# A change to a kernel

A Trainium2 kernel in Tile. Each change is traced through the code before it is run; then its result is given, and at the end why.

## The inputs

From the reference program:

~~~python
kernel_name = 'mk_adaln_d2_jaxref_r8_933be4'
~~~

The reference program's inputs, by name, type and shape:

~~~text
L0_attn_x: float32 [4, 1024, 128]
L0_attn_Wq: float32 [128, 128]
L0_attn_bq: float32 [128]
L0_attn_Wk: float32 [128, 128]
L0_attn_bk: float32 [128]
L0_attn_Wv: float32 [128, 128]
L0_attn_bv: float32 [128]
L0_attn_Wo: float32 [128, 128]
L0_attn_bo: float32 [128]
L0_ffn_gate_w: float32 [16, 128]
L0_ffn_gate_bias: float32 [16]
L0_ffn_w1: float32 [16, 64, 128]
L0_ffn_w2: float32 [16, 128, 64]
L0_ffn_w3: float32 [16, 64, 128]
L0_ffn_ws1: float32 [64, 128]
L0_ffn_ws2: float32 [128, 64]
L0_ffn_ws3: float32 [64, 128]
L0_c: float32 [4, 128]
L0_wmod: float32 [128, 768]
L1_attn_w_qkv: float32 [384, 128]
L1_attn_w_out: float32 [128, 128]
L1_ffn_wqkv: float32 [2, 128, 1536]
L1_ffn_q_scale: float32 [2, 64]
L1_ffn_k_scale: float32 [2, 64]
L1_ffn_wo: float32 [2, 512, 128]
L1_ffn_ln_g: float32 [2, 128]
L1_ffn_ln_b: float32 [2, 128]
L1_ffn_w1: float32 [2, 128, 682]
L1_ffn_b1: float32 [2, 682]
L1_ffn_w2: float32 [2, 341, 128]
L1_ffn_b2: float32 [2, 128]
L1_c: float32 [4, 128]
L1_wmod: float32 [128, 768]
~~~

## The kernel

This version passes the check below. Parts that the changes do not touch are left out, as marked.

~~~python
from contextlib import ExitStack
import numpy as np
import concourse.bass as bass
import concourse.tile as tile
from concourse import mybir
from concourse._compat import with_exitstack
from concourse.masks import make_identity
F32 = mybir.dt.float32
BF16 = mybir.dt.bfloat16
AF = mybir.ActivationFunctionType
ALU = mybir.AluOpType
AX = mybir.AxisListType
PSUM = bass.MemoryType.PSUM
P = 128
B, N, D = 4, 1024, 128
NT = N // P
BLK = 512
NB = N // BLK
NEG = -1.0e30
H0 = 16
E, INTER, TOPK, NG, TOPG = 16, 64, 4, 4, 2
PREFIX = 16
HEADS, DH, DEPTH = 8, 64, 2
HID = 341
CH = (128, 128, 85)
V_BO, V_LG, V_LB, V_B1, V_B2, V_END = 0, 1, 3, 5, 17, 19
C1_END = 1360
R_BQ, R_BV, R_GB, R_QK, R_END = 0, 128, 256, 272, 272 + 2 * 2 * DH
@with_exitstack
def adaln_blocks(ctx: ExitStack, tc: tile.TileContext, a: dict, out: bass.AP):
    nc = tc.nc
    pe, act, dve, pool = nc.tensor, nc.scalar, nc.vector, nc.gpsimd
    cp = ctx.enter_context(tc.tile_pool(name="const", bufs=1))
    res = ctx.enter_context(tc.tile_pool(name="res", bufs=1))
    def const(name, shape, dtype=F32):
        return cp.tile(shape, dtype, tag=name, name=name)
    def const0(name, shape):
        return c0.tile(shape, F32, tag=name, name=name)
    def bc(ap, shape):
        return ap.unsqueeze(len(ap.shape)).to_broadcast(shape)
    hp = ctx.enter_context(tc.tile_pool(name="hT", bufs=1))
    both = ctx.enter_context(ExitStack())
    pre = both.enter_context(tc.tile_pool(name="pre", bufs=1, side="right"))
    ctx0 = ctx.enter_context(ExitStack())
    c0 = ctx0.enter_context(tc.tile_pool(name="const0", bufs=1))
    xp = ctx0.enter_context(tc.tile_pool(name="xin", bufs=4))
    xin = []
    def load_x(b):
        t = xp.tile([P, NT, D], F32, tag="xin", name=f"xin{b}")
        nc.sync.dma_start(out=t, in_=a["x"][b * N : (b + 1) * N, :].rearrange("(t p) d -> p t d", p=P))
        xin.append(t)
# ... lines 52 to 60 left out
    cols = const("cols", [P, V_END])
# ... lines 62 to 69 left out
    ident = const("ident", [P, P])
# ... lines 71 to 73 left out
    nhalf = const("nhalf", [P, 4])
    pool.memset(nhalf, -0.5)
    xT = [res.tile([P, N], F32, tag=f"xT{b}", name=f"xT{b}") for b in range(B)]
    mods = []
    with tc.tile_pool(name="modps", bufs=2, space=PSUM) as mp:
        sc = const("sc", [P, 2, B])
        act.activation(sc, cT, AF.Silu)
        for blk in range(2):
            ps = mp.tile([P, 6, B], F32, tag="mod", name=f"modps{blk}")
# ... lines 83 to 88 left out
            for j in (2, 5):
                sgn = cp.tile([P, B], F32, tag=f"sgn{blk}{j}", name=f"sgn{blk}{j}")
                dve.tensor_scalar(sgn, m[:, j, :], 0.0, 2.0, ALU.is_ge, ALU.mult)
                mag = cp.tile([P, B], F32, tag=f"mag{blk}{j}", name=f"mag{blk}{j}")
                dve.tensor_scalar(mag, m[:, j, :], -1.0, None, ALU.mult)
                dve.tensor_tensor(mag, mag, m[:, j, :], ALU.max)
                dve.tensor_scalar(mag, mag, 0.25, None, ALU.max)
                dve.scalar_tensor_tensor(m[:, j, :], sgn, -1.0, mag, ALU.add, ALU.mult)
            mods.append(m)
    def ln_in(tp, src, wp, name):
        if src is not None:
            for i in range(4):
                pe.transpose(tp[:, i, :], src[:, i * P : (i + 1) * P], ident)
        st = wp.tile([P, 4, 6], F32, tag="st", name=f"st_{name}")
        mv = wp.tile([P, 4, 2], F32, tag="mv", name=f"mv_{name}")
        for i in range(4):
            dve.bn_stats(st[:, i, :], tp[:, i, :])
        for i in range(4):
            dve.bn_aggr(mv[:, i, :], st[:, i, :])
        xh = wp.tile([P, 4, D], F32, tag="xh", name=f"xh_{name}")
        dve.tensor_tensor(xh, tp, mv[:, :, 0:1].to_broadcast([P, 4, D]), ALU.subtract)
        rv = wp.tile([P, 4, 1], F32, tag="rv", name=f"rv_{name}")
        pool.tensor_scalar(rv, mv[:, :, 1:2], 1e-5, None, ALU.add)
        pool.tensor_tensor(rv, rv, nhalf[:, 0:4].unsqueeze(2), ALU.pow)
        pool.tensor_tensor(xh, xh, rv.to_broadcast([P, 4, D]), ALU.mult)
        return xh
    def ln_out(tq, xh, dst, scale, bias):
        for i in range(4):
            pe.transpose(tq[:, i * P : (i + 1) * P], xh[:, i, :], ident)
        act.activation(dst, tq, AF.Identity, bias=bias, scale=scale)
    m = mods[0]
    hT = [hp.tile([P, N], F32, tag=f"hT{b}", name=f"hT{b}") for b in range(B)]
    wgate = const0("wgate", [P, E])
    nc.sync.dma_start(out=wgate, in_=a["wgate"])
    tri = const0("tri", [P, NG * NG])
    nc.sync.dma_start(out=tri, in_=a["tri"].partition_broadcast(P))
    w1 = const0("w1", [P, E * INTER])
    nc.sync.dma_start(out=w1, in_=a["w1"])
    w3 = const0("w3", [P, E * INTER])
    nc.sync.dma_start(out=w3, in_=a["w3"])
# ... lines 129 to 143 left out
    with tc.tile_pool(name="mkp", bufs=1) as wp:
        mk32 = wp.tile([P, 2 * P + 64], F32, tag="mk32", name="mk32")
        nc.sync.dma_start(out=mk32, in_=a["masks"])
        dve.tensor_copy(mk, mk32)
        c32 = wp.tile([P, C1_END], F32, tag="c32", name="c32")
# ... lines 149 to 157 left out
    KB = 32
    W3 = 3 * KB
    NC = N // KB
    NG8 = B * NT
    hm32, hm64 = hx[:, 0:32], hx[:, 32:96]
    ps = both.enter_context(tc.tile_pool(name="ps", bufs=1, space=PSUM))
    kept1 = {}
    odd = []
    def of(b):
        return odd[0] if b % 2 else pre
    def queries(b, k):
        s = slice(k * BLK, (k + 1) * BLK)
        if k == 0:
            kept1[b, "q"] = of(b).tile([P, N], F32, tag="q", name=f"q1_{b}")
        qp = ps.tile([P, BLK], F32, tag="m", name=f"qp_{b}_{k}")
        pe.matmul(qp, lhsT=wqkv1[:, 0, :], rhs=hT[b][:, s], start=True, stop=True)
        act.activation(kept1[b, "q"][:, s], qp, AF.Copy, scale=scale1)
    def keys(b, k):
        s = slice(k * BLK, (k + 1) * BLK)
        if k == 0:
            kept1[b, "kx"] = of(b).tile([P, NC, 4, KB], F32, tag="kx", name=f"kx_{b}")
            kept1[b, "kg"] = of(b).tile([P, H0, PREFIX], F32, tag="kg", name=f"kg_{b}")
            kept1[b, "nmt"] = of(b).tile([P, N + 2 * KB], BF16, tag="nmt", name=f"nmt_{b}")
            pool.memset(kept1[b, "nmt"][:, N:], 0.0)
        kx, kg = kept1[b, "kx"], kept1[b, "kg"]
        kp = ps.tile([P, BLK], F32, tag="m", name=f"kp_{b}_{k}")
        pe.matmul(kp, lhsT=wqkv1[:, 1, :], rhs=hT[b][:, s], start=True, stop=True)
        kt = pre.tile([P, BLK], F32, tag="k", name=f"k1_{b}_{k}", bufs=2)
# ... lines 186 to 196 left out
    def prefix_values(b):
        hr = pre.tile([P, 8, PREFIX], F32, tag="hrg", name=f"hrg_{b}", bufs=2)
        pool.tensor_copy(hr, hT[b][:, 0:PREFIX].unsqueeze(1).to_broadcast([P, 8, PREFIX]))
        vp = ps.tile([P, D], F32, tag="m", name=f"vgp_{b}")
        pe.matmul(vp, lhsT=hr.rearrange("p h k -> p (h k)"), rhs=wqkv1[:, 2, :], start=True, stop=True)
        vg = pre.tile([P, 2, 64], F32, tag="vg", name=f"vg_{b}", bufs=2)
        dve.tensor_tensor(vg, vp.rearrange("p (g c) -> p g c", g=2), hm64.unsqueeze(1).to_broadcast([P, 2, 64]), ALU.mult)
        kept1[b, "vg"] = vg
    def scores(b, t):
        nt = f"{b}_{t}"
        q1, kx, kg = kept1[b, "q"], kept1[b, "kx"], kept1[b, "kg"]
        S = [ps.tile([P, 512], F32, tag="s", name=f"s_{nt}_{j}", bufs=4) for j in range(4)]
# ... lines 209 to 226 left out
        mx = pre.tile([P, H0], F32, tag="mx", name=f"mx_{nt}", bufs=3)
        for j in range(4):
            dve.tensor_reduce(mx[:, 4 * j : 4 * j + 4], sv[j], AX.X, ALU.max, negate=True)
        nm = pre.tile([P, 4, 2, H0], BF16, tag="nm", name=f"nm_{nt}", bufs=3)
# ... lines 231 to 234 left out
    def maxima(b, t):
        nm, S = kept1[b, t, "nm"]
        tp = S[:, 448:512].bitcast(BF16)
        pe.transpose(tp, nm.rearrange("p r l h -> p (r l h)"), identb)
        act.copy(kept1[b, "nmt"][:, t * P : (t + 1) * P], tp)
# ... lines 240 to 242 left out
    with (
        tc.tile_pool(name="b0d", bufs=2, space=bass.MemoryType.DRAM) as dr,
        tc.tile_pool(name="b0c", bufs=1) as wc,
        tc.tile_pool(name="b0r", bufs=1) as wr,
        tc.tile_pool(name="b0b", bufs=2) as wb,
        tc.tile_pool(name="b0", bufs=3) as wp,
        tc.manual_schedule(engines={mybir.EngineType.PE}),
    ):
        kept = {}
        def mid(name, shape=(P, BLK)):
            return ps.tile(list(shape), F32, tag="t", name=name, bufs=2)
        def blk(k):
            return slice(k * BLK, (k + 1) * BLK)
        def norm0(b, k):
            kept[b, k, "xh"] = ln_in(xin[b][:, 4 * k : 4 * k + 4, :], None, wp, f"h0_{b}_{k}")
        def features(b, k):
            tp = mid(f"xtr_{b}_{k}")
            for i in range(4):
                pe.transpose(tp[:, i * P : (i + 1) * P], xin[b][:, 4 * k + i, :], ident)
            act.copy(xT[b][:, blk(k)], tp)
        def norm_in(b, k, nm):
            kept[b, k, "xh"] = ln_in(mid(f"in_{nm}_{b}_{k}", (P, 4, D)), xT[b][:, blk(k)], wp, f"{nm}_{b}_{k}")
        def norm_out(b, k, nm, mm, jscale, jbias):
            ln_out(mid(f"out_{nm}_{b}_{k}"), kept.pop((b, k, "xh")), hT[b][:, blk(k)], mm[:, jscale, b : b + 1], mm[:, jbias, b : b + 1])
        def qv(b, k, half):
            nm = f"{b}_{k}"
            if half == 0:
                q = kept[b, k, "q"] = wp.tile([P, 4, D], F32, tag="q", name=f"q_{nm}")
                v = kept[b, k, "v"] = wp.tile([P, 4, D + 1], F32, tag="v", name=f"v_{nm}")
# ... lines 272 to 283 left out
            red = wp.tile([P, 4 * H0], F32, tag="red", name=f"red_{nm}")
# ... lines 285 to 287 left out
            sm = wp.tile([P, 4 * H0], F32, tag="sm", name=f"sm_{nm}")
# ... lines 289 to 291 left out
            ek = kept[b, k, "ek"] = wp.tile([P, 4, D], F32, tag="ek", bufs=2, name=f"ek_{nm}")
            act.activation(ek, q, AF.Exp)
        def context(b, k):
            if k == 0:
                kept[b, "qT"] = wb.tile([P, N], F32, tag="qT", name=f"qT0_{b}")
                kept[b, "ctx"] = ps.tile([P, D + 1], F32, tag="m", name=f"ctx_{b}")
# ... lines 298 to 306 left out
            rs = wp.tile([P, 1], F32, tag="rs", name=f"rs_{b}")
            dve.reciprocal(rs, cps[:, D : D + 1])
            cx = kept[b, "cx"] = wp.tile([P, H0, 8], F32, tag="cx", name=f"cx_{b}")
            dve.tensor_scalar(cx, cps[:, 0:D].rearrange("p (h e) -> p h e", e=8), rs, s_attn, ALU.mult, ALU.mult)
            dve.tensor_tensor(cx, cx, bc(hm16, [P, H0, 8]), ALU.mult)
        def turn_context(b):
            tp = mid(f"cxtr_{b}")
            pe.transpose(tp[:, 0:P], kept[b, "cx"].rearrange("p h e -> p (h e)"), ident)
            kept[b, "cxT"] = wp.tile([P, D], F32, tag="cxT", name=f"cxT_{b}")
            act.copy(kept[b, "cxT"], tp[:, 0:P])
        def join_context(b):
            mps = mid(f"mps_{b}")
            pe.matmul(mps[:, 0:D], lhsT=kept[b, "cxT"], rhs=wo0, start=True, stop=True)
            kept[b, "mo"] = wp.tile([P, D], F32, tag="mo", name=f"mo_{b}")
            act.copy(kept[b, "mo"], mps[:, 0:D])
        def attended(b, k):
            ops = mid(f"o0_{b}_{k}")
            pe.matmul(ops, lhsT=kept[b, "mo"], rhs=kept[b, "qT"][:, blk(k)], start=True, stop=True)
            og = wp.tile([P, BLK], F32, tag="og", bufs=2, name=f"og_{b}_{k}")
            act.activation(og, ops, AF.Identity, bias=gabo[:, b : b + 1], scale=m[:, 2, b : b + 1])
            pool.tensor_tensor(xT[b][:, blk(k)], xT[b][:, blk(k)], og, ALU.add)
        def group_rank(gm, nm):
            shape = [P, NT, NG, NG]
            own, other = gm.unsqueeze(3).to_broadcast(shape), gm.unsqueeze(2).to_broadcast(shape)
            eq, gt = wr.tile(shape, F32, tag="geq", name=f"geq_{nm}"), wr.tile(shape, F32, tag="ggt", name=f"ggt_{nm}")
# ... lines 332 to 337 left out
            r = wr.tile([P, NT, NG], F32, tag="rank", name=f"rank_{nm}")
            dve.tensor_reduce(r, gt, AX.X, ALU.add)
            return r
        run_ = [wr.tile([P, NT, 8 + E], F32, tag=f"run{i}", name=f"run{i}") for i in range(3)]
        for x in run_:
            pool.memset(x[:, :, 0:8], 0.0)
        def route(b):
# ... lines 345 to 347 left out
            so = wr.tile([P, NT, E], F32, tag="so", name=f"so_{b}")
            act.activation(so, lg, AF.Sigmoid)
            sb = wr.tile([P, NT, E], F32, tag="sb", name=f"sb_{b}")
            dve.tensor_tensor(sb, so, rows[:, R_GB : R_GB + E].unsqueeze(1).to_broadcast([P, NT, E]), ALU.add)
            gm = wr.tile([P, NT, NG], F32, tag="gm", name=f"gm_{b}")
# ... lines 353 to 355 left out
            pen = wr.tile([P, NT, NG], F32, tag="pen", name=f"pen_{b}")
# ... lines 357 to 361 left out
            top = wr.tile([P, NT, 8], F32, tag="top", name=f"top_{b}")
# ... lines 363 to 368 left out
            n = wr.tile([P, NT, 1], F32, tag="above", name=f"above_{b}")
# ... lines 370 to 375 left out
            cb = kept[b, "comb"] = wr.tile([P, NT, E], F32, tag="comb", name=f"comb{b}", bufs=2)
            dve.tensor_tensor(cb, sb, so, ALU.mult)
        def spread(b, k):
            tp = mid(f"combtr_{b}_{k}")
            for i in range(4):
                pe.transpose(tp[0:E, i * P : (i + 1) * P], kept[b, "comb"][:, 4 * k + i, :], ident)
            ct = wb.tile([E, BLK], F32, tag="ct", name=f"ct_{b}_{k}")
            act.copy(ct, tp[0:E, :])
            cd = dr.tile([E, BLK], F32, tag="cd", name=f"cd_{b}_{k}")
            nc.sync.dma_start(out=cd, in_=ct)
            cw = kept[b, k, "cw"] = wc.tile([P, E // 2, BLK], F32, tag="cw", name=f"cw_{b}_{k}", bufs=2)
            for e in range(E):
                j = e % 2 * INTER
                nc.sync.dma_start(out=cw[j : j + INTER, e // 2, :], in_=cd[e : e + 1, :].partition_broadcast(INTER))
        def shared_hidden(b):
            hh = []
            for i in range(2):
                h = ps.tile([P, BLK], F32, tag="s", name=f"hs{i}_{b}", bufs=4)
                for k in range(NB):
                    pe.matmul(h[k * INTER : (k + 1) * INTER, :], lhsT=ws13[:, i, :], rhs=hT[b][:, blk(k)], start=True, stop=True)
                hh.append(h)
            u = wp.tile([P, BLK], F32, tag="u", name=f"us_{b}")
            act.activation(u, hh[0], AF.Silu)
            g = kept[b, "gs"] = wb.tile([P, BLK], F32, tag="gs", name=f"gs_{b}")
            dve.tensor_tensor(g, u, hh[1], ALU.mult)
        def hidden(b, k, c):
            nm = f"{b}_{k}_{c}"
            hh = []
            for w in (w1, w3):
                h = ps.tile([P, BLK], F32, tag="s", name=f"h_{nm}", bufs=4)
                pe.matmul(h, lhsT=w[:, c * P : (c + 1) * P], rhs=hT[b][:, blk(k)], start=True, stop=True)
                hh.append(h)
            u = wp.tile([P, BLK], F32, tag="u", name=f"u_{nm}")
            act.activation(u, hh[0], AF.Silu)
            pool.tensor_tensor(u, u, kept[b, k, "cw"][:, c, :], ALU.mult)
            g = kept[b, k, c, "g"] = wp.tile([P, BLK], F32, tag="g", name=f"g_{nm}")
            dve.tensor_tensor(g, u, hh[1], ALU.mult)
        def mixed(b, k, c):
            if c == 0:
                kept[b, "y"] = ps.tile([P, BLK], F32, tag="o", name=f"y_{b}_{k}")
                at = slice(k * INTER, (k + 1) * INTER)
                pe.matmul(kept[b, "y"], lhsT=ws2[at, :], rhs=kept[b, "gs"][at, :], start=True, stop=False)
            y = kept[b, "y"]
            pe.matmul(y, lhsT=w2[:, c, :], rhs=kept.pop((b, k, c, "g")), start=False, stop=(c == E // 2 - 1))
            if c == E // 2 - 1:
                dve.scalar_tensor_tensor(xT[b][:, blk(k)], y, m[:, 5, b : b + 1], xT[b][:, blk(k)], ALU.mult, ALU.add)
        rest = (lambda: None,)
        def first(b):
            r = [(norm0, b, 0), (features, b, 0), (norm0, b, 1), (norm_out, b, 0, "h0", m, 1, 0), (features, b, 1)]
            r += [(qv, b, 0, 0), (norm_out, b, 1, "h0", m, 1, 0), (qv, b, 0, 1), (qv, b, 1, 0), (qv, b, 1, 1)]
            return r + [rest, rest, (context, b, 0), rest, (context, b, 1)]
        def second(b):
            r = [(turn_context, b), (join_context, b), (attended, b, 0), (attended, b, 1)]
            r += [rest, (norm_in, b, 0, "h1"), (norm_in, b, 1, "h1"), rest, rest]
            r += [(norm_out, b, 0, "h1", m, 4, 3), (norm_out, b, 1, "h1", m, 4, 3)]
            return r + [(route, b)]
        def third(b):
            mm = mods[1]
            r = [(norm_in, b, k, "h2") for k in range(NB)]
            return r + [(norm_out, b, k, "h2", mm, 1, 0) for k in range(NB)]
        def run(steps):
            for f, *args in steps:
                f(*args)
        def braid(*chains):
            out = []
            for i in range(max(lag + len(c) for lag, c in chains)):
                for lag, c in chains:
                    out += c[max(0, i - lag) : max(0, i - lag + 1)]
            return out
# ... lines 445 to 483 left out
    c1 = ctx.enter_context(tc.tile_pool(name="const1", bufs=1))
    def const1(name, shape):
        return c1.tile(shape, F32, tag=name, name=name)
    wl = []
    for l in range(DEPTH):
# ... lines 489 to 492 left out
        for j, r in enumerate(CH):
            nc.sync.dma_start(out=w[3][:r, j, :], in_=a["mw2"][l][j * P : j * P + r, :])
        wl.append(w)
    abs_ = [const1(f"ab_{l}", [P, 2, NT, 2, DH]) for l in range(DEPTH)]
    hsp = ctx.enter_context(tc.tile_pool(name="hs", bufs=2))
    hs = {}
    def shift(key, b, lo, hi):
        h = hs[key] = hsp.tile([P, hi - lo], F32, tag=f"hs{hi - lo}", name="hs_" + "_".join(map(str, key)))
        nc.sync.dma_start(out=h[0:64, :], in_=hT[b][0:64, lo:hi])
        if lo == 0:
            pool.memset(h[64:128, 0:1], 0.0)
            nc.sync.dma_start(out=h[64:128, 1:], in_=hT[b][64:128, 0 : hi - 1])
        else:
            nc.sync.dma_start(out=h[64:128, :], in_=hT[b][64:128, lo - 1 : hi - 1])
    def rotary(tab, ab, l):
        here = tc.keep_in_program_order
        qk0 = R_QK + l * 2 * DH
        for w in range(2):
            for half in range(2):
                to, of = slice(32 * half, 32 * half + 32), qk0 + w * DH + 32 - 32 * half
                here(pool.tensor_tensor(
                    ab[:, 1, :, w, to], tab[:, 1, :, w, to], rows[:, of : of + 32].unsqueeze(1).to_broadcast([P, NT, 32]), ALU.mult
                ))
            of = qk0 + w * DH
            here(pool.tensor_tensor(
                ab[:, 0, :, w, :], tab[:, 0, :, w, :], rows[:, of : of + DH].unsqueeze(1).to_broadcast([P, NT, DH]), ALU.mult
            ))
        for i in range(2):
            here(pool.tensor_scalar(ab[:, i, :, 0, :], ab[:, i, :, 0, :], 8.0, None, ALU.mult))
    m = mods[1]
    with (
        tc.tile_pool(name="w6o", bufs=1) as wo6,
        tc.tile_pool(name="w6b", bufs=2) as wb,
        tc.tile_pool(name="w6", bufs=3) as wp,
        tc.manual_schedule(engines={mybir.EngineType.PE}),
    ):
        odd.append(wo6)
        tab = wb.tile([P, 2, NT, 2, DH], F32, tag="tab", name="tab", bufs=1)
        nc.sync.dma_start(out=tab, in_=a["tab"])
        def values(b, t):
            hr = wp.tile([P, 4, 4, KB], F32, tag="hr", name=f"hr_{b}_{t}")
            pool.tensor_copy(hr, hT[b][:, t * P : (t + 1) * P].rearrange("p (c k) -> p c k", k=KB).unsqueeze(2).to_broadcast([P, 4, 4, KB]))
            vp = ps.tile([P, 4, D], F32, tag="m", name=f"vp_{b}_{t}")
            for c in range(4):
                pe.matmul(vp[:, c, :], lhsT=hr[:, c].rearrange("p h k -> p (h k)"), rhs=wqkv1[:, 2, :], start=True, stop=True)
            v = wp.tile([P, 16, 32], F32, tag="vb", name=f"vb_{b}_{t}", bufs=4)
            dve.tensor_tensor(v, vp.rearrange("p c (j e) -> p (c j) e", e=32), hm32.unsqueeze(1).to_broadcast([P, 16, 32]), ALU.mult)
            kept1[b, t, "v"] = v
        def weights(b, t, js):
            nt = f"{b}_{t}"
            q1, kx, nmt = kept1[b, "q"], kept1[b, "kx"], kept1[b, "nmt"]
            T = {}
            for j in js:
                rw = slice(32 * j, 32 * j + 32)
                T[j] = ps.tile([P, 4, W3], F32, tag="t", name=f"t_{nt}_{j}", bufs=2)
# ... lines 548 to 560 left out
            for j in js:
                pt = wp.tile([P, 4, W3], F32, tag="pt", name=f"pt_{nt}_{j}", bufs=14)
                act.activation(pt, T[j], AF.Exp)
                kept1[b, t, "p", j] = pt
        def prefix(b, t):
            s = slice(t * P, (t + 1) * P)
            q1, kg, nmt = kept1[b, "q"], kept1[b, "kg"], kept1[b, "nmt"]
            G = kept1.pop("go", None)
            if G is None:
                G = ps.tile([P, 4, P], F32, tag="o", name=f"o_{b}_{t}_x")
            G = G[:, 2:4, :]
# ... lines 572 to 576 left out
            pg = wp.tile([P, 2, P], F32, tag="pg", name=f"pg_{b}_{t}")
            act.activation(pg, G, AF.Exp)
            kept1[b, t, "pg"] = pg
        def outputs(b, t):
            O = ps.tile([P, 4, P], F32, tag="o", name=f"o_{b}_{t}")
# ... lines 582 to 599 left out
            if t % 4 == 0:
                kept1[b, t // 4, "os"] = wb.tile([P, BLK], F32, tag="os", name=f"os_{b}_{t}")
            os = kept1[b, t // 4, "os"]
            rs = wp.tile([P, P], F32, tag="rs", name=f"rs_{b}_{t}")
            dve.reciprocal(rs, O[:, 1, :])
            dve.tensor_tensor(os[:, (t % 4) * P : (t % 4 + 1) * P], O[:, 0, :], rs, ALU.mult)
        def project_out(b, k):
            s = slice(k * BLK, (k + 1) * BLK)
            yp = ps.tile([P, BLK], F32, tag="m", name=f"y1_{b}_{k}")
            pe.matmul(yp, lhsT=wout1, rhs=kept1[b, k, "os"], start=True, stop=True)
            dve.scalar_tensor_tensor(xT[b][:, s], yp, mods[1][:, 2, b : b + 1], xT[b][:, s], ALU.mult, ALU.add)
        def tokens(b, k, nm):
            tp = ps.tile([P, BLK], F32, tag="m", name=f"in_{nm}_{b}_{k}")
            for i in range(4):
                pe.transpose(tp[:, i * P : (i + 1) * P], xT[b][:, k * BLK + i * P : k * BLK + (i + 1) * P], ident)
            xt = wb.tile([P, 4, D], F32, tag="xt", name=f"xt_{nm}_{b}_{k}", bufs=1)
            act.copy(xt.rearrange("p i d -> p (i d)"), tp)
            kept1[b, k, "xh"] = ln_in(xt, None, wb, f"{nm}_{b}_{k}")
        def normed(b, k, nm):
            j = 1 if nm == "h2" else 4
            tq = ps.tile([P, BLK], F32, tag="m", name=f"out_{nm}_{b}_{k}")
            ln_out(tq, kept1.pop((b, k, "xh")), hT[b][:, k * BLK : (k + 1) * BLK], m[:, j, b : b + 1], m[:, j - 1, b : b + 1])
            if k == NB - 1 and b < 2 and nm == "h3":
                shift((0, b), b, 0, N)
        def when(g, f, *args):
            if 0 <= g < NG8:
                f(*divmod(g, NT), *args)
# ... lines 627 to 653 left out
    yT = hT
    with (
        tc.tile_pool(name="p8s", bufs=2, space=PSUM) as pS,
        tc.tile_pool(name="p8m", bufs=6, space=PSUM) as pM,
        tc.tile_pool(name="w8b", bufs=2) as wb,
        tc.tile_pool(name="w8", bufs=3) as wp,
        tc.manual_schedule(engines={mybir.EngineType.PE}),
    ):
        kept = {}
        def project(l, b, t, w):
            nt = f"{l}_{b}_{t}_{w}"
            if w == 0:
                kept[l, b, t, "ss"] = wp.tile([P, 2, HEADS], F32, tag="ss", name=f"ss_{nt}", bufs=5)
            ps = pM.tile([P, BLK], F32, tag="mid", name=f"qk_{nt}")
            pe.matmul(ps, lhsT=hs[l, b][:, t * P : (t + 1) * P], rhs=wl[l][0][:, w, :], start=True, stop=True)
            ph = ps.rearrange("p (h e) -> p h e", e=DH)
            sq = wp.tile([P, HEADS, DH], F32, tag="sq", name=f"sq_{nt}", bufs=2)
            act.activation(sq, ph, AF.Square)
            co = wp.tile([P, HEADS, DH], F32, tag=f"co{w}", name=f"co_{nt}")
            dve.tensor_tensor(co, ph, abs_[l][:, 0, t, w, :].unsqueeze(1).to_broadcast([P, HEADS, DH]), ALU.mult)
            si = wp.tile([P, HEADS, DH], F32, tag="si", name=f"si_{nt}", bufs=2)
            ex = bass.AP(tensor=ps.tensor, offset=ps.offset + 32, ap=[ps.ap[0], [DH, HEADS], [-32, 2], [1, 32]])
            sn = abs_[l][:, 1, t, w, :].rearrange("p (i e) -> p i e", i=2).unsqueeze(1).to_broadcast([P, HEADS, 2, 32])
            dve.tensor_tensor(si.rearrange("p h (i e) -> p h i e", i=2), ex, sn, ALU.mult)
            ss = kept[l, b, t, "ss"]
            dve.tensor_reduce(ss[:, w, :], sq, AX.X, ALU.add)
            if w == 1:
                pool.tensor_scalar(ss, ss, 1.0e-24, None, ALU.max)
                pool.tensor_tensor(ss, ss, nhalf[:, 0:2].unsqueeze(2).to_broadcast([P, 2, HEADS]), ALU.pow)
            pool.tensor_tensor(co, co, si, ALU.add)
            if w == 1:
                pool.tensor_tensor(co, co, bc(ss[:, 1, :], [P, HEADS, DH]), ALU.mult)
            kept[l, b, t, "co", w] = co
        def turn(l, b, t, w):
            nt = f"{l}_{b}_{t}_{w}"
            co = kept.pop((l, b, t, "co", w)).rearrange("p h e -> p (h e)")
            tp = pM.tile([P, 4, P], F32, tag="mid", name=f"qktr_{nt}")
            for i in range(4):
                pe.transpose(tp[:, i, :], co[:, i * P : (i + 1) * P], ident)
            if w == 0:
                kept[l, b, t, "q"] = wp.tile([P, 4, P], F32, tag="qT", name=f"qT_{nt}")
                act.copy(kept[l, b, t, "q"], tp)
                return
            if t == 0:
                kept[l, b, "k"] = wb.tile([P, 4, 64 + N], F32, tag="kT", name=f"kT_{nt}", bufs=1)
                pool.memset(kept[l, b, "k"][:, :, 0:64], 0.0)
            dve.tensor_copy(kept[l, b, "k"][:, :, 64 + t * P : 64 + (t + 1) * P], tp)
        def values(l, b, t):
            nt = f"{l}_{b}_{t}"
            ps = pM.tile([P, BLK], F32, tag="mid", name=f"v_{nt}")
            pe.matmul(ps, lhsT=hs[l, b][:, t * P : (t + 1) * P], rhs=wl[l][0][:, 2, :], start=True, stop=True)
            v = wp.tile([P, HEADS, DH + 1], F32, tag="v", name=f"vs_{nt}")
            pool.memset(v[:, :, DH : DH + 1], 1.0)
            act.copy(v[:, :, 0:DH], ps.rearrange("p (h e) -> p h e", e=DH))
            ve = wp.tile([P, HEADS, DH + 1], F32, tag="ve", name=f"ve_{nt}")
# ... lines 709 to 714 left out
        def scores(l, b, t):
            nt = f"{l}_{b}_{t}"
            q, k = kept[l, b, t, "q"], kept[l, b, "k"]
            S = [pS.tile([P, 4, P], F32, tag="s", name=f"s_{nt}_{j}") for j in range(2)]
# ... lines 719 to 731 left out
            mx = wp.tile([P, 2, 4], F32, tag="mx", name=f"mx_{nt}")
# ... lines 733 to 736 left out
            for j in range(2):
                pr = wp.tile([P, 4, P], F32, tag="pr", name=f"pr_{nt}_{j}", bufs=4)
# ... lines 739 to 741 left out
        def flip(l, b, t, j):
            nt = f"{l}_{b}_{t}_{j}"
            pr = kept.pop((l, b, t, "pr", j))
            tp = pM.tile([P, 4, P], F32, tag="mid", name=f"ptr_{nt}")
            for c in range(4):
                pe.transpose(tp[:, c, :], pr[:, c, :], ident)
            pt = wp.tile([P, 4, P], F32, tag="pt", name=f"pt_{nt}", bufs=4)
            act.copy(pt, tp)
            kept[l, b, t, "pt", j] = pt
        def outputs(l, b, t, j):
            nt = f"{l}_{b}_{t}_{j}"
            pt = kept.pop((l, b, t, "pt", j))
            o = pM.tile([P, BLK], F32, tag="mid", name=f"o_{nt}")
# ... lines 755 to 759 left out
            rs = wp.tile([P, 4, 1], F32, tag="rs", name=f"rs_{nt}", bufs=4)
            dve.reciprocal(rs, o[:, :, DH : DH + 1])
            if j == 0:
                kept[l, b, t, "o"] = wp.tile([P, 4, 2, DH], F32, tag="on", name=f"on_{nt}", bufs=2)
            dve.tensor_tensor(kept[l, b, t, "o"][:, :, j, :], o[:, :, 0:DH], rs.to_broadcast([P, 4, DH]), ALU.mult)
        def back(l, b, t):
            nt = f"{l}_{b}_{t}"
            on = kept.pop((l, b, t, "o"))
            tp = pM.tile([P, 4, P], F32, tag="mid", name=f"otr_{nt}")
            for c in range(4):
                pe.transpose(tp[:, c, :], on[:, c, :, :].rearrange("p j e -> p (j e)"), ident)
            i = t % 4
            if i == 0:
                kept[l, b, t // 4, "os"] = wb.tile([P, 4, BLK], F32, tag="os", name=f"os_{nt}")
            act.copy(kept[l, b, t // 4, "os"][:, :, i * P : (i + 1) * P], tp)
        def project_out(l, b, k):
            s = slice(k * BLK, (k + 1) * BLK)
            os = kept[l, b, k, "os"]
            yp = pM.tile([P, BLK], F32, tag="mid", name=f"yp_{l}_{b}_{k}")
            for c in range(4):
                pe.matmul(yp, lhsT=wl[l][1][:, c, :], rhs=os[:, c, :], start=(c == 0), stop=(c == 3))
            dve.tensor_tensor(yT[b][:, s], yT[b][:, s], yp, ALU.add)
        def norm_in(b, k, src, key):
            tp = pM.tile([P, 4, D], F32, tag="mid", name=f"in_{key}_{b}_{k}")
            kept[key, b, k] = ln_in(tp, src, wp, f"{key}_{b}_{k}")
        def norm_out(b, k, dst, key, scale, bias):
            tq = pM.tile([P, BLK], F32, tag="mid", name=f"out_{key}_{b}_{k}")
            ln_out(tq, kept.pop((key, b, k)), dst, scale, bias)
        def after3(b, k, step):
            s = slice(k * BLK, (k + 1) * BLK)
            if step == 0:
                norm_in(b, k, xT[b][:, s], "h3")
            else:
                norm_out(b, k, yT[b][:, s], "h3", m[:, 4, b : b + 1], m[:, 3, b : b + 1])
        def mlp_shift(l, b, k):
            shift(("m", l, b, k), b, k * BLK, (k + 1) * BLK)
        def mlp_in(l, b, k):
            norm_in(b, k, hs["m", l, b, k], f"m{l}")
        def mlp_out(l, b, k):
            hn = kept["hn", b, k] = wp.tile([P, BLK], F32, tag="hn", name=f"hn{l}_{b}_{k}", bufs=2)
            norm_out(b, k, hn, f"m{l}", cols[:, V_LG + l : V_LG + l + 1], cols[:, V_LB + l : V_LB + l + 1])
        def mlp_gate(l, b, k):
            for j, r in enumerate(CH):
                nm = f"{l}_{b}_{k}_{j}"
                gp = pM.tile([P, BLK], F32, tag="mid", name=f"gm_{nm}")
                pe.matmul(gp[:r], lhsT=wl[l][2][:, HID + j * P : HID + j * P + r], rhs=kept["hn", b, k], start=True, stop=True)
                g = kept["ge", b, k, j] = wp.tile([P, BLK], F32, tag="ge", name=f"ge_{nm}")
                bg = V_B1 + 6 * l + 3 + j
                act.activation(g[:r], gp[:r], AF.Gelu, bias=cols[:r, bg : bg + 1])
        def mlp_up(l, b, k):
            for j, r in enumerate(CH):
                nm = f"{l}_{b}_{k}_{j}"
                ap = pM.tile([P, BLK], F32, tag="mid", name=f"a_{nm}")
                pe.matmul(ap[:r], lhsT=wl[l][2][:, j * P : j * P + r], rhs=kept["hn", b, k], start=True, stop=True)
                g, ba = kept["ge", b, k, j], V_B1 + 6 * l + j
                dve.scalar_tensor_tensor(g[:r], ap[:r], cols[:r, ba : ba + 1], g[:r], ALU.add, ALU.mult)
        def mlp_down(l, b, k):
            s = slice(k * BLK, (k + 1) * BLK)
            y = pM.tile([P, BLK], F32, tag="mid", name=f"ym{l}_{b}_{k}")
            for j, r in enumerate(CH):
                pe.matmul(y, lhsT=wl[l][3][:r, j, :], rhs=kept["ge", b, k, j][:r], start=(j == 0), stop=(j == 2))
            dve.scalar_tensor_tensor(yT[b][:, s], y, cols[:, V_B2 + l : V_B2 + l + 1], yT[b][:, s], ALU.add, ALU.add)
            if l == DEPTH - 1:
                dve.scalar_tensor_tensor(xT[b][:, s], yT[b][:, s], m[:, 5, b : b + 1], xT[b][:, s], ALU.mult, ALU.add)
        def write(b, k):
            tp = pM.tile([P, BLK], F32, tag="mid", name=f"otr_{b}_{k}")
            for i in range(4):
                pe.transpose(tp[:, i * P : (i + 1) * P], xT[b][:, k * BLK + i * P : k * BLK + (i + 1) * P], ident)
            o = wp.tile([P, 4, D], F32, tag="out", name=f"out_{b}_{k}", bufs=2)
            act.copy(o.rearrange("p t d -> p (t d)"), tp)
            r0 = b * N + k * BLK
            nc.sync.dma_start(out=out[r0 : r0 + BLK, :].rearrange("(t p) d -> p t d", p=P), in_=o)
        steps = {}
        def at(g, f, *args):
            steps.setdefault(g, []).append((f, args))
        last = B - 1
        for k in range(NB):
            at(k, after3, last, k, 0)
            at(2 + k, after3, last, k, 1)
        for l in range(DEPTH):
            for b in range(B):
                g = (l * B + b) * NT
                if (l, b) not in hs:
                    at(g - 4, shift, (l, b), b, 0, N)
                fast = l == DEPTH - 1 and b == last
                for k, f, later, sooner in (
                    (0, mlp_shift, 8, 7), (0, mlp_in, 9, 8), (0, mlp_out, 11, 9), (0, mlp_gate, 12, 9), (0, mlp_up, 13, 10),
                    (1, mlp_shift, 12, 11), (1, mlp_in, 13, 12), (0, mlp_down, 14, 12), (1, mlp_out, 15, 13),
                    (1, mlp_gate, 16, 13), (1, mlp_up, 17, 14), (1, mlp_down, 18, 15),
                ):
                    at(g + (sooner if fast else later), f, l, b, k)
                if l == DEPTH - 1:
                    at(g + (13 if fast else 16), write, b, 0)
                    at(g + (16 if fast else 20), write, b, 1)
        tiles = DEPTH * B * NT
        def when(g, f, *args):
            if 0 <= g < tiles:
                f(g // (B * NT), g // NT % B, g % NT, *args)
        for g in range(-2, tiles + 12):
# ... lines 859 to 872 left out
            f0 = g - 7 if g < tiles - 2 else g - 6
            if f0 % 4 == 0 and 0 <= f0 < tiles and g != tiles - 1:
                project_out(f0 // (B * NT), f0 // NT % B, f0 % NT // 4)
            for f, args in side[1:]:
                f(*args)
def _masks():
    p = np.arange(P)[:, None] % 64
    c = np.arange(P)[None, :]
    d = p - (c - 64)
    out = [p == c % 64, np.where((d >= 0) & (d <= 64), 0.0, NEG), np.full((P, 64), NEG)]
    return np.concatenate([x.astype(np.float32) for x in out], 1)
# ... lines 884 to 909 left out
def _own_head():
    p = np.arange(P)[:, None]
    return np.concatenate([p // n == np.arange(w)[None, :] // 8 for n, w in ((32, 32), (16, 64))], 1).astype(np.float32)
def _head_masks():
    p = np.arange(P)[:, None]
    parts = [p // 8 == np.arange(H0)[None, :], (p // 8) % 4 == np.arange(4)[None, :]]
    return np.concatenate(parts, 1).astype(np.float32)
def _tri():
    return (np.arange(NG)[None, :] < np.arange(NG)[:, None]).reshape(1, -1).astype(np.float32)
# ... lines 919 to 927 left out
    scale = base[None, :] ** power[:, None]
    scale = np.concatenate([scale, scale], -1)
# ... lines 930 to 938 left out
    cols = np.concatenate(
        [
            i["L0_attn_bo"].reshape(1, D),
            i["L1_ffn_ln_g"],
            i["L1_ffn_ln_b"],
            b1.reshape(DEPTH * 6, P),
# ... lines 945 to 982 left out
def kernel(**inputs):
# ... lines 984 to 987 left out
    aps = {
        k: nc.dram_tensor(f"in_{k}", list(v.shape), mybir.dt.from_np(v.dtype), kind="ExternalInput").ap() for k, v in arrays.items()
    }
    out = nc.dram_tensor("out_0", [B * N, D], F32, kind="ExternalOutput").ap()
# ... lines 992 to 996 left out
~~~

## The check

Each version is built for the chip and then run in the instruction-level simulator with its race detector on. The run must end, and the outputs must be finite and agree with the reference within bounds. A version can fail by a data race, a semaphore race, a deadlock, NaN or inf, wrong values, a read of memory that it has not written, or a refusal by the build. The simulator fills memory that was never written with NaN and refuses most reads of bytes that still belong to an earlier tile. Tile gives a tile its slot at its first write; tiles of one tag take their slots in the order in which the code first writes them, while other ready work may be reordered; a deadlock over slots is found when the kernel is built. The race detector takes semaphore waits and drains, with what follows from them, as order. Queue order serves between TensorE's matmuls and transposes, except in the row-tile case below; on another engine it does not order a compute instruction's write after an earlier compute instruction's read, whatever the distance. It also counts as data races, when nothing orders them, two engines on one PSUM bank and 32-partition quadrant, reads included; two matmuls from different row tiles of one tiling mode into one bank and quadrant; and two Pool instructions in which different Q7 cores both read or both write the same 16 partitions, the cores being counted from each operand's start partition. A wait on an engine's compute instruction covers its earlier compute instructions. Most reads of SBUF or PSUM bytes last written under another tensor's name are refused, padding included.

## Change 1, to the kernel above

~~~diff
--- before.py
+++ after.py
@@ -95,29 +95,36 @@
                 dve.tensor_scalar(mag, mag, 0.25, None, ALU.max)
                 dve.scalar_tensor_tensor(m[:, j, :], sgn, -1.0, mag, ALU.add, ALU.mult)
             mods.append(m)
-    def ln_in(tp, src, wp, name):
+    def ln_in(tp, src, wp, name, n=4):
         if src is not None:
             for i in range(4):
                 pe.transpose(tp[:, i, :], src[:, i * P : (i + 1) * P], ident)
-        st = wp.tile([P, 4, 6], F32, tag="st", name=f"st_{name}")
+        tps = tp if isinstance(tp, list) else [tp]
+        h, w = len(tps), D // len(tps)
+        st = wp.tile([P, 4, 2, 6], F32, tag="st", name=f"st_{name}")
         mv = wp.tile([P, 4, 2], F32, tag="mv", name=f"mv_{name}")
-        for i in range(4):
-            dve.bn_stats(st[:, i, :], tp[:, i, :])
-        for i in range(4):
-            dve.bn_aggr(mv[:, i, :], st[:, i, :])
+        for i in range(n):
+            for e in range(h):
+                dve.bn_stats(st[:, i, e, :], tps[e][:, i, :])
+        for i in range(n):
+            dve.bn_aggr(mv[:, i, :], st[:, i, 0:h])
         xh = wp.tile([P, 4, D], F32, tag="xh", name=f"xh_{name}")
-        dve.tensor_tensor(xh, tp, mv[:, :, 0:1].to_broadcast([P, 4, D]), ALU.subtract)
+        for e in range(h):
+            dve.tensor_tensor(xh[:, 0:n, e * w : (e + 1) * w], tps[e][:, 0:n], mv[:, 0:n, 0:1].to_broadcast([P, n, w]), ALU.subtract)
         rv = wp.tile([P, 4, 1], F32, tag="rv", name=f"rv_{name}")
-        pool.tensor_scalar(rv, mv[:, :, 1:2], 1e-5, None, ALU.add)
-        pool.tensor_tensor(rv, rv, nhalf[:, 0:4].unsqueeze(2), ALU.pow)
-        pool.tensor_tensor(xh, xh, rv.to_broadcast([P, 4, D]), ALU.mult)
+        pool.tensor_scalar(rv[:, 0:n], mv[:, 0:n, 1:2], 1e-5, None, ALU.add)
+        pool.tensor_tensor(rv[:, 0:n], rv[:, 0:n], nhalf[:, 0:n].unsqueeze(2), ALU.pow)
+        pool.tensor_tensor(xh[:, 0:n], xh[:, 0:n], rv[:, 0:n].to_broadcast([P, n, D]), ALU.mult)
         return xh
-    def ln_out(tq, xh, dst, scale, bias):
-        for i in range(4):
+    def ln_out(tq, xh, dst, scale, bias, n=4):
+        for i in range(n):
             pe.transpose(tq[:, i * P : (i + 1) * P], xh[:, i, :], ident)
-        act.activation(dst, tq, AF.Identity, bias=bias, scale=scale)
+        act.activation(dst, tq[:, 0 : n * P], AF.Identity, bias=bias, scale=scale)
     m = mods[0]
-    hT = [hp.tile([P, N], F32, tag=f"hT{b}", name=f"hT{b}") for b in range(B)]
+    hT0 = [hp.tile([P, 4 + N], F32, tag=f"hT{b}", name=f"hT{b}") for b in range(B)]
+    for x in hT0:
+        pool.memset(x[:, 0:4], 0.0)
+    hT = [x[:, 4:] for x in hT0]
     wgate = const0("wgate", [P, E])
     nc.sync.dma_start(out=wgate, in_=a["wgate"])
     tri = const0("tri", [P, NG * NG])
@@ -496,14 +503,10 @@
     abs_ = [const1(f"ab_{l}", [P, 2, NT, 2, DH]) for l in range(DEPTH)]
     hsp = ctx.enter_context(tc.tile_pool(name="hs", bufs=2))
     hs = {}
-    def shift(key, b, lo, hi):
-        h = hs[key] = hsp.tile([P, hi - lo], F32, tag=f"hs{hi - lo}", name="hs_" + "_".join(map(str, key)))
-        nc.sync.dma_start(out=h[0:64, :], in_=hT[b][0:64, lo:hi])
-        if lo == 0:
-            pool.memset(h[64:128, 0:1], 0.0)
-            nc.sync.dma_start(out=h[64:128, 1:], in_=hT[b][64:128, 0 : hi - 1])
-        else:
-            nc.sync.dma_start(out=h[64:128, :], in_=hT[b][64:128, lo - 1 : hi - 1])
+    def shift(l, b):
+        h = hs[l, b] = hsp.tile([P, N], F32, tag="hs", name=f"hs_{l}_{b}")
+        nc.sync.dma_start(out=h[0:64, :], in_=hT[b][0:64, :])
+        nc.sync.dma_start(out=h[64:128, :], in_=hT0[b][64:128, 3 : 3 + N])
     def rotary(tab, ab, l):
         here = tc.keep_in_program_order
         qk0 = R_QK + l * 2 * DH
@@ -620,7 +623,7 @@
             tq = ps.tile([P, BLK], F32, tag="m", name=f"out_{nm}_{b}_{k}")
             ln_out(tq, kept1.pop((b, k, "xh")), hT[b][:, k * BLK : (k + 1) * BLK], m[:, j, b : b + 1], m[:, j - 1, b : b + 1])
             if k == NB - 1 and b < 2 and nm == "h3":
-                shift((0, b), b, 0, N)
+                shift(0, b)
         def when(g, f, *args):
             if 0 <= g < NG8:
                 f(*divmod(g, NT), *args)
@@ -663,7 +666,7 @@
         def project(l, b, t, w):
             nt = f"{l}_{b}_{t}_{w}"
             if w == 0:
-                kept[l, b, t, "ss"] = wp.tile([P, 2, HEADS], F32, tag="ss", name=f"ss_{nt}", bufs=5)
+                kept[l, b, t, "ss"] = wp.tile([P, 2, HEADS], F32, tag="ss", name=f"ss_{nt}", bufs=4)
             ps = pM.tile([P, BLK], F32, tag="mid", name=f"qk_{nt}")
             pe.matmul(ps, lhsT=hs[l, b][:, t * P : (t + 1) * P], rhs=wl[l][0][:, w, :], start=True, stop=True)
             ph = ps.rearrange("p (h e) -> p h e", e=DH)
@@ -772,63 +775,67 @@
             if i == 0:
                 kept[l, b, t // 4, "os"] = wb.tile([P, 4, BLK], F32, tag="os", name=f"os_{nt}")
             act.copy(kept[l, b, t // 4, "os"][:, :, i * P : (i + 1) * P], tp)
-        def project_out(l, b, k):
-            s = slice(k * BLK, (k + 1) * BLK)
-            os = kept[l, b, k, "os"]
-            yp = pM.tile([P, BLK], F32, tag="mid", name=f"yp_{l}_{b}_{k}")
+        def project_out(l, b, lo, hi):
+            w, i = hi - lo, lo % BLK
+            os = kept[l, b, lo // BLK, "os"]
+            yp = pM.tile([P, BLK], F32, tag="mid", name=f"yp_{l}_{b}_{lo}")[:, 0:w]
             for c in range(4):
-                pe.matmul(yp, lhsT=wl[l][1][:, c, :], rhs=os[:, c, :], start=(c == 0), stop=(c == 3))
-            dve.tensor_tensor(yT[b][:, s], yT[b][:, s], yp, ALU.add)
-        def norm_in(b, k, src, key):
-            tp = pM.tile([P, 4, D], F32, tag="mid", name=f"in_{key}_{b}_{k}")
-            kept[key, b, k] = ln_in(tp, src, wp, f"{key}_{b}_{k}")
-        def norm_out(b, k, dst, key, scale, bias):
-            tq = pM.tile([P, BLK], F32, tag="mid", name=f"out_{key}_{b}_{k}")
-            ln_out(tq, kept.pop((key, b, k)), dst, scale, bias)
+                pe.matmul(yp, lhsT=wl[l][1][:, c, :], rhs=os[:, c, i : i + w], start=(c == 0), stop=(c == 3))
+            dve.tensor_tensor(yT[b][:, lo:hi], yT[b][:, lo:hi], yp, ALU.add)
         def after3(b, k, step):
             s = slice(k * BLK, (k + 1) * BLK)
             if step == 0:
-                norm_in(b, k, xT[b][:, s], "h3")
+                tp = pM.tile([P, 4, D], F32, tag="mid", name=f"in_h3_{b}_{k}")
+                kept["h3", b, k] = ln_in(tp, xT[b][:, s], wp, f"h3_{b}_{k}")
             else:
-                norm_out(b, k, yT[b][:, s], "h3", m[:, 4, b : b + 1], m[:, 3, b : b + 1])
-        def mlp_shift(l, b, k):
-            shift(("m", l, b, k), b, k * BLK, (k + 1) * BLK)
-        def mlp_in(l, b, k):
-            norm_in(b, k, hs["m", l, b, k], f"m{l}")
-        def mlp_out(l, b, k):
-            hn = kept["hn", b, k] = wp.tile([P, BLK], F32, tag="hn", name=f"hn{l}_{b}_{k}", bufs=2)
-            norm_out(b, k, hn, f"m{l}", cols[:, V_LG + l : V_LG + l + 1], cols[:, V_LB + l : V_LB + l + 1])
-        def mlp_gate(l, b, k):
+                tq = pM.tile([P, BLK], F32, tag="mid", name=f"out_h3_{b}_{k}")
+                ln_out(tq, kept.pop(("h3", b, k)), yT[b][:, s], m[:, 4, b : b + 1], m[:, 3, b : b + 1])
+        def mlp_in(l, b, lo, hi):
+            n = (hi - lo) // P
+            tp = [pM.tile([P, 4, 64], F32, tag="mid", name=f"in_m{l}_{b}_{lo}_{e}") for e in range(2)]
+            for i in range(n):
+                for e in range(2):
+                    rw, c = slice(64 * e, 64 * e + 64), 4 + lo + i * P - e
+                    pe.transpose(tp[e][:, i, :], hT0[b][rw, c : c + P], ident[rw, rw])
+            kept["m", b, lo] = ln_in(tp, None, wp, f"m{l}_{b}_{lo}", n=n)
+        def mlp_out(l, b, lo, hi):
+            hn = wp.tile([P, BLK], F32, tag="hn", name=f"hn{l}_{b}_{lo}", bufs=2)
+            kept["hn", b, lo] = hn[:, 0 : hi - lo]
+            tq = pM.tile([P, BLK], F32, tag="mid", name=f"out_m{l}_{b}_{lo}")
+            ln_out(tq, kept.pop(("m", b, lo)), kept["hn", b, lo], cols[:, V_LG + l : V_LG + l + 1], cols[:, V_LB + l : V_LB + l + 1], (hi - lo) // P)
+        def mlp_gate(l, b, lo, hi):
+            w = hi - lo
             for j, r in enumerate(CH):
-                nm = f"{l}_{b}_{k}_{j}"
-                gp = pM.tile([P, BLK], F32, tag="mid", name=f"gm_{nm}")
-                pe.matmul(gp[:r], lhsT=wl[l][2][:, HID + j * P : HID + j * P + r], rhs=kept["hn", b, k], start=True, stop=True)
-                g = kept["ge", b, k, j] = wp.tile([P, BLK], F32, tag="ge", name=f"ge_{nm}")
+                nm = f"{l}_{b}_{lo}_{j}"
+                gp = pM.tile([P, BLK], F32, tag="mid", name=f"gm_{nm}")[:r, 0:w]
+                pe.matmul(gp, lhsT=wl[l][2][:, HID + j * P : HID + j * P + r], rhs=kept["hn", b, lo], start=True, stop=True)
+                g = wp.tile([P, w], F32, tag=f"ge{w}", name=f"ge_{nm}", bufs=3 if w == BLK else 5)
+                g = kept["ge", b, lo, j] = g[:r]
                 bg = V_B1 + 6 * l + 3 + j
-                act.activation(g[:r], gp[:r], AF.Gelu, bias=cols[:r, bg : bg + 1])
-        def mlp_up(l, b, k):
+                act.activation(g, gp, AF.Gelu, bias=cols[:r, bg : bg + 1])
+        def mlp_up(l, b, lo, hi):
             for j, r in enumerate(CH):
-                nm = f"{l}_{b}_{k}_{j}"
-                ap = pM.tile([P, BLK], F32, tag="mid", name=f"a_{nm}")
-                pe.matmul(ap[:r], lhsT=wl[l][2][:, j * P : j * P + r], rhs=kept["hn", b, k], start=True, stop=True)
-                g, ba = kept["ge", b, k, j], V_B1 + 6 * l + j
-                dve.scalar_tensor_tensor(g[:r], ap[:r], cols[:r, ba : ba + 1], g[:r], ALU.add, ALU.mult)
-        def mlp_down(l, b, k):
-            s = slice(k * BLK, (k + 1) * BLK)
-            y = pM.tile([P, BLK], F32, tag="mid", name=f"ym{l}_{b}_{k}")
+                ap = pM.tile([P, BLK], F32, tag="mid", name=f"a_{l}_{b}_{lo}_{j}")[:r, 0 : hi - lo]
+                pe.matmul(ap, lhsT=wl[l][2][:, j * P : j * P + r], rhs=kept["hn", b, lo], start=True, stop=True)
+                g, ba = kept["ge", b, lo, j], V_B1 + 6 * l + j
+                dve.scalar_tensor_tensor(g, ap, cols[:r, ba : ba + 1], g, ALU.add, ALU.mult)
+        def mlp_down(l, b, lo, hi):
+            s = slice(lo, hi)
+            y = pM.tile([P, BLK], F32, tag="mid", name=f"ym{l}_{b}_{lo}")[:, 0 : hi - lo]
             for j, r in enumerate(CH):
-                pe.matmul(y, lhsT=wl[l][3][:r, j, :], rhs=kept["ge", b, k, j][:r], start=(j == 0), stop=(j == 2))
+                pe.matmul(y, lhsT=wl[l][3][:r, j, :], rhs=kept["ge", b, lo, j], start=(j == 0), stop=(j == 2))
             dve.scalar_tensor_tensor(yT[b][:, s], y, cols[:, V_B2 + l : V_B2 + l + 1], yT[b][:, s], ALU.add, ALU.add)
             if l == DEPTH - 1:
                 dve.scalar_tensor_tensor(xT[b][:, s], yT[b][:, s], m[:, 5, b : b + 1], xT[b][:, s], ALU.mult, ALU.add)
-        def write(b, k):
-            tp = pM.tile([P, BLK], F32, tag="mid", name=f"otr_{b}_{k}")
-            for i in range(4):
-                pe.transpose(tp[:, i * P : (i + 1) * P], xT[b][:, k * BLK + i * P : k * BLK + (i + 1) * P], ident)
-            o = wp.tile([P, 4, D], F32, tag="out", name=f"out_{b}_{k}", bufs=2)
-            act.copy(o.rearrange("p t d -> p (t d)"), tp)
-            r0 = b * N + k * BLK
-            nc.sync.dma_start(out=out[r0 : r0 + BLK, :].rearrange("(t p) d -> p t d", p=P), in_=o)
+        def write(l, b, lo, hi):
+            n = (hi - lo) // P
+            tp = pM.tile([P, BLK], F32, tag="mid", name=f"otr_{b}_{lo}")
+            for i in range(n):
+                pe.transpose(tp[:, i * P : (i + 1) * P], xT[b][:, lo + i * P : lo + (i + 1) * P], ident)
+            o = wp.tile([P, 4, D], F32, tag="out", name=f"out_{b}_{lo}", bufs=2)
+            act.copy(o[:, 0:n].rearrange("p t d -> p (t d)"), tp[:, 0 : n * P])
+            r0 = b * N
+            nc.sync.dma_start(out=out[r0 + lo : r0 + hi, :].rearrange("(t p) d -> p t d", p=P), in_=o[:, 0:n])
         steps = {}
         def at(g, f, *args):
             steps.setdefault(g, []).append((f, args))
@@ -840,22 +847,32 @@
             for b in range(B):
                 g = (l * B + b) * NT
                 if (l, b) not in hs:
-                    at(g - 4, shift, (l, b), b, 0, N)
-                fast = l == DEPTH - 1 and b == last
-                for k, f, later, sooner in (
-                    (0, mlp_shift, 8, 7), (0, mlp_in, 9, 8), (0, mlp_out, 11, 9), (0, mlp_gate, 12, 9), (0, mlp_up, 13, 10),
-                    (1, mlp_shift, 12, 11), (1, mlp_in, 13, 12), (0, mlp_down, 14, 12), (1, mlp_out, 15, 13),
-                    (1, mlp_gate, 16, 13), (1, mlp_up, 17, 14), (1, mlp_down, 18, 15),
+                    at(g - 4, shift, l, b)
+                if l == DEPTH - 1 and b == last:
+                    continue
+                for k, f, after in (
+                    (0, mlp_in, 9), (0, mlp_out, 11), (0, mlp_gate, 12), (0, mlp_up, 13), (1, mlp_in, 13), (0, mlp_down, 14),
+                    (1, mlp_out, 15), (1, mlp_gate, 16), (1, mlp_up, 17), (1, mlp_down, 18),
                 ):
-                    at(g + (sooner if fast else later), f, l, b, k)
+                    at(g + after, f, l, b, k * BLK, (k + 1) * BLK)
                 if l == DEPTH - 1:
-                    at(g + (13 if fast else 16), write, b, 0)
-                    at(g + (16 if fast else 20), write, b, 1)
+                    at(g + 16, write, l, b, 0, BLK)
+                    at(g + 19, write, l, b, BLK, N)
         tiles = DEPTH * B * NT
+        parts = ((0, BLK), (BLK, BLK + 2 * P), (BLK + 2 * P, N))
+        for g, fs in (
+            (-1, ((project_out, 0),)),
+            (0, ((mlp_in, 0), (project_out, 1))),
+            (1, ((mlp_out, 0), (mlp_in, 1), (mlp_gate, 0))),
+            (2, ((mlp_out, 1), (mlp_gate, 1), (project_out, 2), (mlp_up, 0), (mlp_in, 2), (mlp_down, 0), (mlp_up, 1), (mlp_out, 2))),
+            (3, ((mlp_gate, 2), (mlp_down, 1), (mlp_up, 2), (write, 0), (mlp_down, 2), (write, 1), (write, 2))),
+        ):
+            for f, i in fs:
+                at(tiles + g, f, DEPTH - 1, last, *parts[i])
         def when(g, f, *args):
             if 0 <= g < tiles:
                 f(g // (B * NT), g // NT % B, g % NT, *args)
-        for g in range(-2, tiles + 12):
+        for g in range(-2, tiles + 4):
             side = steps.get(g, [])
             when(g, scores)
             when(g + 2, project, 0)
@@ -870,9 +887,10 @@
             when(g - 2, outputs, 1)
             when(g, values)
             when(g - 3, back)
-            f0 = g - 7 if g < tiles - 2 else g - 6
-            if f0 % 4 == 0 and 0 <= f0 < tiles and g != tiles - 1:
-                project_out(f0 // (B * NT), f0 // NT % B, f0 % NT // 4)
+            f0 = g - 7
+            if f0 % 4 == 0 and 0 <= f0 < tiles - NT:
+                lo = f0 % NT * P
+                project_out(f0 // (B * NT), f0 // NT % B, lo, lo + BLK)
             for f, args in side[1:]:
                 f(*args)
 def _masks():
~~~

### Trace

1. Inventory of the diff, in order.
- `ln_in`: takes a list of sources and a count `n`; `st` grows to [P,4,2,6]; `xh`, `rv` and `mv` uses are cut to `0:n`.
- `ln_out`: `n` transposes, and the activation reads `tq[:, 0 : n * P]`.
- `hT0`: tiles of 4+N columns with four zero columns; `hT` becomes views from column 4.
- `shift`: whole batch only, tag `hs`, two DMAs; the 512-wide tag goes away. The call in `normed` follows.
- `ss`: bufs 5 to 4.
- `project_out`, `mlp_*` and `write` take `lo, hi`; `mlp_in` transposes `hT0` by 64-row halves into two `mid` tiles; tags `ge512` (3) and `ge256` (5).
- Steps table: the last batch of the last layer runs as `parts` 512/256/256, and the loop ends at `tiles + 4`.
- In-loop `project_out` is limited to `f0 < tiles - NT`.

2. Shifted indices. The removed code gave `h[64:128, t]` = token t-1 and zero at t=0. Now the DMA reads `hT0[b][64:128, 3 : 3 + N]`: column 3 is zeroed by `pool.memset(x[:, 0:4], 0.0)`, and column 4+t-1 is token t-1. In `mlp_in`, `c = 4 + lo + i * P - e`. For lo=0, i=0, e=1 the columns are 3..130; for lo=768, i=1, e=1 they are 899..1026; for e=0 the last is 1027, inside the 1028 columns. Every column from 4 up is written through `hT[b]` by the norms. Nothing but the memset writes columns 0:4.

3. Does `mlp_in` still see values from before the MLP at the block edge? Block 1 reads column 511 of rows 64..127. On the ordinary path `mlp_in` k=1 is at g+13 and `mlp_down` k=0 at g+14, so the read is traced first. `project_out` of block 0 is at g+7 (f0=g), and of block 1 at g+11, before the `mlp_in` calls at 9 and 13. These accesses overlap in the same tile, so Tile orders the DVE write after the PE read.

4. The tail, with tiles=64, last batch base 56. b=2 of layer 1 has base 48 and contributes gate k1 at 64, up at 65, down at 66, write at 67. It is added before `parts`, so it takes `side[0]`, and the tail calls fall in `side[1:]`, after `back`.
- 63: `project_out` 0 needs `back` of tiles 56..59; tile 59 is at 62.
- 64: `mlp_in` 0, then `project_out` 1; `back` of tile 61 is at 64, earlier in the iteration.
- 65: `mlp_out` 0, `mlp_in` 1 (column 511, down 0 still to come), gate 0.
- 66: `project_out` 2 after `back` of tile 63; `mlp_in` 2 follows it, and reads token 767 before down 1 at 67. Down 0 follows `mlp_in` 1.
- 67: gate 2, down 1, up 2, write 0, down 2, write 1, write 2. `range(-2, tiles + 4)` includes 67.

Step 63 has `mlp_out` of b=2 as `side[0]`, so `project_out` 0 is in `side[1:]`. The in-loop call stops at f0=52 (g=59), so no block is projected twice.

5. Row tiles. `pe.transpose(tp[e][:, i, :], hT0[b][rw, c : c + P], ident[rw, rw])` takes K=64 at partition 0 or 64, both operands on the same partitions; `ident[64:128, 64:128]` is itself an identity. The output is 128 partitions by 64 columns. The Trainium skill's PSUM page says different row tiles must not write one bank at once. Do e=0 and e=1 share a bank? `tp` is two separate `mid` tiles, and PSUM tiles are padded to a bank, so they do not. When a slot passes to another tile, the new write waits for the DVE readers, which waited for the old transposes; that is a semaphore order, not queue order alone.

6. Statistics. `bn_stats` runs over two halves of 64 into `st[:, i, 0]` and `st[:, i, 1]`; `bn_aggr` reads `st[:, i, 0:h]`. With h=1 only the first six entries are read, all written. With h=2 both are. Equal halves aggregate to the 128-feature mean and variance. The subtract has one PSUM input and `mv` in SBUF, as the PSUM page requires. With n=2, entries 2 and 3 of `mv`, `rv` and `xh` stay unwritten; `ln_out` loops `range(n)`, so they stay unread. Pool touches only SBUF here.

7. `ge512`, three slots. Gate 0 at 65 wants them while b=2 k1's tiles live until down at 66. Its three matmuls go to three of six `mid` banks; the Gelus wait. The next PE work is 66's `side[0]`, the down, whose `y` takes one of the other three banks and which needs only finished `ge` values. Lines 859 to 872 may put other work before it, partly unseen; on the printed lines at 66 only `back` of tile 63 remains of the tile stages. The slots then free. No cycle is formed.

8. `ge256`, five slots for six tiles. Part 1 takes three at 66, gate 2 takes two at 67, and the sixth waits for part 1's first tile, last read by down 1. Down 1 is traced after gate 2's matmuls. Does down 1 wait for the sixth Gelu? Its `y` is the next `mid` tile; only the third `gp` is stuck, since Gelus 0 and 1 have slots, and the other five banks empty by ACT and DVE work already possible. Its inputs come from up 1 at 66, on DVE. So its first matmul finishes, frees the slot, and the Gelu proceeds.

9. `hn`, two slots. b=2 k1 is last read by up at 65 (`side[0]`); part 0 takes a slot at 65, part 1 at 66, and part 2 only after up 0 at 66. Correct order. `xh` has three slots and one or two live. `ss`: scores(t) at t, project(t+4) at t+2; three tiles overlap, so four hold, as far as the unseen lines of `scores` end its use there.

10. `hs`: (0,2) is written at 12, after values of tile 7 at 7; (1,0) is written at 28, after down of (0,0) k1 at 18. `write` uses `o[:, 0:n]` and matching output rows for each part. `kept` keys `lo` agree between `mlp_out`, gate, up and down. The `g[:r]` views keep the 85-row chunk.

11. Space. `hs512` gave back 4096 bytes; `ge256` adds 5120, `st` 288 in `w8`, the `hT0` tiles at most 128 with padding, and `ss` gives back one slot. Net growth is a little over 1 KiB in the last phase and a few hundred bytes in the first. The total cannot be formed from the printed lines; this is the remaining doubt.

12. Weighing. No fault was found. The riskiest new access is the 64-row transpose reading column `4 + lo - 1` across a block edge; it is closed by tracing `mlp_in` of the next part before `mlp_down` of the previous, and by one `mid` tile per row half. The version is expected to pass, with SBUF space as the likeliest miss.

Verdict before the run: it passes the check (chance of passing: 80 in 100).

### Result

The version passed the check. It also gave the right result on a Trainium2 chip.

## Why change 1 passed

A near version produced NaN or inf:

~~~text
output 0 (4, 1024, 128): relative error nan (under 2e-2 is asked for); farthest at (2, 512, 0): nan for -19.219295501708984; 65536 of 524288 elements are not finite
~~~

From that version to this one:

~~~diff
--- before.py
+++ after.py
@@ -858,5 +858,5 @@
                 if l == DEPTH - 1:
                     at(g + 16, write, l, b, 0, BLK)
-                    at(g + 20, write, l, b, BLK, N)
+                    at(g + 19, write, l, b, BLK, N)
         tiles = DEPTH * B * NT
         parts = ((0, BLK), (BLK, BLK + 2 * P), (BLK + 2 * P, N))
~~~

The change shortens the main loop from `range(-2, tiles + 12)` to `range(-2, tiles + 4)`. With `tiles` = 64, the last trip is 67. A step filed in `steps` beyond that trip is never fetched by `steps.get(g, [])`, and nothing complains.

The last batch has its own schedule, ending at `tiles` + 3 = 67. The tightest other entry is batch 2 of the last layer: g = (1·4 + 2)·8 = 48. The line `at(g + 19, write, l, b, BLK, N)` files its second block at 67, after `mlp_down` at 48 + 18 = 66.

The near version's `g + 20` files that write at 68, so it is never issued. The message fits exactly: the farthest element is (2, 512, 0), and 65536 = 512·128 elements are not finite, which is rows 512 to 1023 of batch 2. Those output bytes were never written, and the simulator fills such memory with NaN. The old `g + 20` was safe because its loop ran to 75.

The rule comes from the code: the dictionary is drained only for trips inside the range. What the near version leaves on a chip is not run.

The trace in hindsight. The forecast was right. Step 4 decided it: it put batch 2's base at 48, its second write at 67, and checked that `range(-2, tiles + 4)` includes 67, which is the line where the near version fails. Recounting confirms 64, 65, 66 and 67 for that batch's gate, up, down and write. Step 12 ranked the 64-row transpose as the riskiest access, while the known near failure lay in the loop end. The pass settles step 11's open doubt about SBUF space and step 7's about unseen work in the loop. Steps 7 and 9 rested partly on left-out lines in the loop and in `scores`.

To carry over. When a change shortens a loop that drains a table of steps keyed by trip, compute the largest key each filing line makes and compare it with the loop's last trip, since a later step is dropped silently.
